# A change to a kernel

A Trainium2 kernel in raw Bass. Each change is traced through the code before it is run; then its result is given, and at the end why.

## The inputs

The reference program's inputs, by name, type and shape:

~~~text
x: float32 [6250, 128]
src: int32 [106250]
dst: int32 [106250]
edge_attr_3: float32 [106250, 3]
edge_attr_64: float32 [106250, 64]
edge_weight: float32 [106250]
L0_gnn_virt_h: float32 [1, 128]
L0_gnn_virt_edge_index: int32 [2, 1]
L0_gnn_Wq: float32 [128, 128]
L0_gnn_bq: float32 [128]
L0_gnn_Wk: float32 [128, 128]
L0_gnn_bk: float32 [128]
L0_gnn_Wv: float32 [128, 128]
L0_gnn_bv: float32 [128]
L1_gnn_W1n: float32 [128, 128]
L1_gnn_b1n: float32 [128]
L1_gnn_W2n: float32 [128, 128]
L1_gnn_b2n: float32 [128]
L1_gnn_W1e: float32 [64, 128]
L1_gnn_b1e: float32 [128]
L1_gnn_W2e: float32 [128, 128]
L1_gnn_b2e: float32 [128]
L1_gnn_gin_eps: float32 []
L1_gnn_rms_w: float32 [128]
L2_gnn_W_up0: float32 [32, 32]
L2_gnn_W_up1: float32 [32, 32]
L2_gnn_mlp_w0: float32 [8, 64]
L2_gnn_mlp_b0: float32 [64]
L2_gnn_mlp_w1: float32 [64, 64]
L2_gnn_mlp_b1: float32 [64]
L2_gnn_mlp_w2: float32 [64, 128]
L2_gnn_mlp_b2: float32 [128]
L2_gnn_W_out0: float32 [64, 32]
L2_gnn_W_out1: float32 [64, 32]
L3_gnn_W_src: float32 [128, 128]
L3_gnn_b_src: float32 [128]
L3_gnn_W_dst: float32 [128, 128]
L3_gnn_b_dst: float32 [128]
L3_gnn_W_v: float32 [128, 128]
L3_gnn_b_v: float32 [128]
~~~

## The kernel

This version passes the check below. Parts that the changes do not touch are left out, as marked.

~~~python
from contextlib import ExitStack
import concourse.bass as bass
from concourse import mybir
P = 128
N_NODES = 6250
N_EDGES = 106250
D = 128
N_TILES = -(-N_NODES // P)
N_CHUNKS = -(-N_EDGES // P)
GROUP = 4
SLOTS = 4
N_GROUPS = -(-(N_CHUNKS + N_TILES - 1) // (GROUP * SLOTS)) * SLOTS
N_ITEMS = GROUP * N_GROUPS
ITEM_TILES = -(-N_ITEMS // P)
ITEMS_PAD = ITEM_TILES * P
BLOCK = 7
N_BLOCKS = N_TILES // BLOCK
assert N_BLOCKS * BLOCK == N_TILES
FULL_TILES = N_NODES // P
REST = N_NODES - FULL_TILES * P
HEADS0, HDIM0 = 8, 16
ED = 64
MUL, NB, RH = 32, 8, 64
SQ3 = 3.0 ** 0.5
AVG = 16.0
FAR = 1 << 20
LOW = -3.0e38
LN_EPS = 1e-5
RMS_EPS = 1.1920929e-07
F32 = mybir.dt.float32
I32 = mybir.dt.int32
ALU = mybir.AluOpType
ACT = mybir.ActivationFunctionType
AX = mybir.AxisListType
DVE_ENGINE = mybir.EngineType.DVE
PE_ENGINE = mybir.EngineType.PE
SP_ENGINE = mybir.EngineType.SP
ds = bass.ds
CLIPPED = "the setup clips tiles and chunks to their tables"
W0 = 128 + HEADS0 + 1
# ... lines 41 to 43 left out
ACC_W = max(W0, W1, W2, W3)
class Counter:
    def __init__(self, sem, by=1):
        self.sem, self.by, self.at, self.per, self.round = sem, by, 0, 0, 0
    def did(self, instruction):
        instruction.then_inc(self.sem, self.by)
        self.at += self.by
        return self, self.at
def wait(engine, *marks):
    last = {}
    for counter, at in marks:
        last[counter] = max(at, last.get(counter, 0))
    for counter, at in last.items():
        engine.wait_ge(counter.sem, counter.round * counter.per + at)
def rounds(nc, counters, engines, n, body, ready):
    for c in counters:
        c.at = c.per = c.round = 0
# ... lines 61 to 63 left out
    with nc.Fori(1, n) as b:
        for c in counters:
            c.round, c.at = b, 0
        for e in engines:
            for c in counters:
                if c.per:
                    e.wait_ge(c.sem, b * c.per)
            e.wait_ge(ready, 1)
        body(b)
    for c in counters:
        assert c.at == c.per
class Phase(ExitStack):
    def __init__(self, nc, tag):
        super().__init__()
        self.nc, self.tag, self.sems = nc, tag, []
    def sb(self, name, shape, dt=F32):
        return self.enter_context(self.nc.sbuf_tensor(f"{self.tag}_{name}", shape, dt))
    def sem(self, name):
        self.sems.append(self.nc.alloc_semaphore(f"{self.tag}_{name}"))
        return self.sems[-1]
    def end(self):
        self.nc.all_engine_barrier()
        self.nc.clear_and_free_semaphores(self.sems)
        self.nc.all_engine_barrier()
class Group:
    def __init__(self, i, slot):
        self.i, self.slot, self.n = i, slot, i * SLOTS + slot
        self.r2 = slot % 2
        self.old = lambda k: not isinstance(self.n, int) or self.n >= k
def pipeline(nc, stages):
    depth = max(lag for lag, _ in stages)
    assert depth <= SLOTS
    def step(i, v):
        for lag, fn in stages:
            u = v - lag
            g = Group(i + u // SLOTS, u % SLOTS)
            if isinstance(g.n, int) and not 0 <= g.n < N_GROUPS:
                continue
            fn(g)
# ... lines 103 to 109 left out
def build(nc, a):
    PE, V, A, G, SP = nc.tensor, nc.vector, nc.scalar, nc.gpsimd, nc.sync
    ENGINES = (PE, V, A, G, SP)
    root = ExitStack()
    def dram(name, shape, dt=F32):
        return nc.dram_tensor(name, shape, dt).ap()
    first_col = dram("dst_heads", [2, ITEMS_PAD], I32)
    item_rows = dram("item_rows", [2, ITEMS_PAD], I32)
    local_d = dram("local_d", [P, ITEMS_PAD])
    local_last_d = dram("local_last_d", [P, ITEMS_PAD])
    src_d = dram("src_d", [P, ITEMS_PAD], I32)
    rhat_d = dram("rhat_d", [P, ITEMS_PAD, 3])
    reset_d = dram("reset_d", [ITEMS_PAD // GROUP, GROUP * P])
    emb_d = dram("emb_d", [ITEMS_PAD // 2, NB, 2, P])
    kv_t = dram("kv_t", [N_TILES * P, 2 * D])
    x1_t = dram("x1_t", [N_TILES * P, D + 1])
    up_t = dram("up_t", [N_TILES * P, D])
    fs_t = dram("fs_t", [N_TILES * P, D])
    fsv_t = dram("fsv_t", [N_TILES * P, 2 * D])
    def by_tile(table):
        return table.rearrange("(t p) d -> p t d", p=P)
    def sb(ctx, name, shape, dt=F32):
        return ctx.enter_context(nc.sbuf_tensor(name, shape, dt))
    x = sb(root, "x", [P, N_TILES, D])
    acc = sb(root, "acc", [P, N_TILES, ACC_W])
    ident = sb(root, "ident", [P, P])
    node_iota = sb(root, "node_iota", [P, P])
    ones_row = sb(root, "ones_row", [1, P])
    tile_of = sb(root, "tile_of", [1, ITEMS_PAD], I32)
    bank = [root.enter_context(nc.psum_tensor(f"bank{i}", [P, 512], F32)) for i in range(8)]
    def counters(ctx):
        return lambda name, by=1: Counter(ctx.sem(name), by)
    def setup():
        with Phase(nc, "set") as ctx:
            make = counters(ctx)
            pe, v, act, g = make("pe"), make("v"), make("act"), make("g")
            dma = lambda name: make(name, 16)
            d_x, d_head, d_items, d_out = dma("d_x"), dma("d_head"), dma("d_items"), dma("d_out")
            d_rows, d_tile = dma("d_rows"), dma("d_tile")
# ... lines 149 to 192 left out
            before = sb(ctx, "before", [P, N_CHUNKS])
            jump = sb(ctx, "jump", [P, N_CHUNKS])
            wait(PE, ident_ready, m0, m)
            for k, (r, lo) in enumerate([(1, 0), (1, 512), (3, 0), (3, 512)]):
                hi = min(lo + 512, N_CHUNKS)
                m = pe.did(PE.matmul(bank[k][:, 0:hi - lo], ones_row[:], row[:, r, lo:hi], start=True, stop=True))
# ... lines 199 to 241 left out
            assert (6 + NB) * ITEMS_PAD <= N_TILES * ACC_W
            reset = sb(ctx, "reset", [P, ITEM_TILES, P])
            tmp = sb(ctx, "tmp", [P, 2, ITEM_TILES, P])
            wait(V, rows_in)
# ... lines 246 to 248 left out
            for q in range(ITEM_TILES):
                m = v.did(V.tensor_scalar(by_item[:, 0, q, :], dst[:, q, 1:P + 1], tile_base[:, q:q + 1], None,
                                          ALU.subtract))
            mb = v.did(V.tensor_tensor(reset[:], dst[:, :, 1:P + 1], dst[:, :, 0:P], ALU.not_equal))
            mc = v.did(V.tensor_tensor(tmp[:, 0], dst[:, :, 1:P + 1], dst[:, :, 2:P + 2], ALU.not_equal))
            wait(V, m, mb, mc)
            m_reset = v.did(V.tensor_scalar(reset[:], reset[:], LOW, None, ALU.mult))
            m = v.did(V.scalar_tensor_tensor(out=tmp[:, 1], in0=by_item[:, 0], scalar=1.0, in1=tmp[:, 0],
                                             op0=ALU.add, op1=ALU.mult))
# ... lines 258 to 276 left out
            wait(SP, m_reset)
            d_out.did(SP.dma_start(reset_d.rearrange("g (i e) -> (g i) e", i=GROUP)
                                   .rearrange("(q p) e -> p q e", p=P), reset[:]))
            table_f = [sb(ctx, f"table{k}", [P, ITEMS_PAD]) for k in range(2)]
            table_src = sb(ctx, "table_src", [P, ITEMS_PAD], I32)
# ... lines 282 to 300 left out
            inside = sb(ctx, "inside", [P, ITEM_TILES, P])
            emb = spare[:, 6 * ITEMS_PAD:(6 + NB) * ITEMS_PAD].rearrange("p (q j e) -> p q j e", q=ITEM_TILES, j=NB)
            mb = v.did(V.tensor_scalar(clipped[:], length[:], 0.0, 1.0, ALU.max, ALU.min))
            m = v.did(V.tensor_scalar(inside[:], length[:], 1.0, NB ** 0.5, ALU.is_le, ALU.mult))
            wait(V, mb, m)
            for j in range(NB):
# ... lines 307 to 311 left out
                wait(V, m)
                m = v.did(V.tensor_tensor(emb[:, :, j, :], tmp[:, 1], inside[:], ALU.mult))
                wait(V, m)
            wait(SP, m)
            half = P // 2
            for q in range(ITEM_TILES):
                for b in range(2):
                    d_out.did(SP.dma_start(emb_d[q * half:(q + 1) * half, :, b, :], emb[b::2, q, :, :]))
            last = (d_out, d_out.at)
            for e in ENGINES:
                wait(e, last, x_in, tile_in)
            ctx.end()
    def node_phase(tag, body, weights=()):
        with Phase(nc, tag) as ctx:
            k = NodePhase(ctx)
            k.load(weights(ctx, k) if weights else [])
            body_fn = body(ctx, k)
            V.memset(k.small[:], 0.0).then_inc(k.ready, 1)
            V.wait_ge(k.ready, 1)
            rounds(nc, k.all, (PE, V, A), N_BLOCKS, body_fn, k.ready)
            for e in ENGINES:
                for c in k.all:
                    e.wait_ge(c.sem, c.per * N_BLOCKS)
            ctx.end()
    class NodePhase:
        def __init__(self, ctx):
            self.ctx, self.sb, self.ready = ctx, ctx.sb, ctx.sem("ready")
            make = counters(ctx)
            self.pe, self.v, self.act = make("pe"), make("v"), make("act")
            self.out = make("out", 16)
            self.w = make("w", 16)
            self.prep = make("prep")
            self.all = [self.pe, self.v, self.act, self.out]
            self.small = ctx.sb("small", [P, 4, BLOCK])
            self.square = ctx.sb("square", [P, BLOCK, D])
        def load(self, pairs):
            for to, of in pairs:
                self.w.did(SP.dma_start(to, of))
            if pairs:
                for e in ENGINES:
                    wait(e, (self.w, self.w.at))
        def prepare(self, engine, instruction):
            wait(engine, self.prep.did(instruction))
        def prepared(self):
            for e in ENGINES:
                wait(e, (self.prep, self.prep.at))
        def then(self, engine, *marks):
            wait(engine, *marks)
            engine.wait_ge(self.ready, 1)
        def transpose(self, of, to, ready, banks):
            wait(PE, *ready)
            done = []
            for n, (lo, hi) in enumerate(((0, 4), (4, BLOCK))):
                for j in range(lo, hi):
                    m = PE.transpose(bank[banks[n]][:, (j - lo) * P:(j - lo + 1) * P], of[:, j, :], ident[:])
                m = self.pe.did(m)
                wait(A, m)
                done.append(self.act.did(A.activation(
                    to[:, lo:hi, :], bank[banks[n]][:, 0:(hi - lo) * P].rearrange("p (t d) -> p t d", d=P),
                    ACT.Copy)))
            return done
        def project(self, pairs, ready, banks):
            wait(PE, *ready)
            out = []
            for n, (lo, hi) in enumerate(((0, 4), (4, BLOCK))):
                for j in range(lo, hi):
                    for k, (xt, w) in enumerate(pairs):
                        m = PE.matmul(bank[banks[n]][:, (j - lo) * P:(j - lo + 1) * P], xt[:, j, :], w,
                                      start=(k == 0), stop=(k == len(pairs) - 1))
                out.append((slice(lo, hi), bank[banks[n]][:, 0:(hi - lo) * P].rearrange("p (t d) -> p t d", d=P),
                            self.pe.did(m)))
            return out
        def moment(self, of, ready, eps, col):
            wait(A, *ready)
            m = self.act.did(A.activation(self.square[:], of, ACT.Square))
            wait(V, m)
# ... lines 388 to 395 left out
            return m
        def layernorm(self, z, to, ready):
            wait(V, *ready)
            m = self.v.did(V.tensor_reduce(self.small[:, 0, :], z, AX.X, ALU.add))
            wait(V, m)
            m = self.v.did(V.tensor_scalar(self.small[:, 0, :], self.small[:, 0, :], 1.0 / D, None, ALU.mult))
            wait(V, m)
            m = self.v.did(V.tensor_tensor(z, z, spread(self.small[:, 0, :]), ALU.subtract))
            m = self.moment(z, [m], LN_EPS, 1)
            wait(V, m)
            return self.v.did(V.tensor_tensor(to, z, spread(self.small[:, 1, :]), ALU.mult))
    def spread(col, width=D):
        return col.unsqueeze(2).to_broadcast([P, col.shape[1], width])
    def tiles_of(row):
        return row.unsqueeze(1).to_broadcast([P, BLOCK, row.shape[1]])
    def vec_row(v):
        return v.rearrange("(a n) -> a n", a=1).to_broadcast([P, v.shape[0]])
    def vec_col(v):
        return v.rearrange("(n a) -> n a", a=1)
    def project0(queries):
        def weights(ctx, k):
            k.wqkv, k.bqkv = k.sb("w3", [P, 3 * D]), k.sb("b3", [P, 3 * D])
            pairs = []
            for n, name in enumerate(("k", "v", "q")):
                pairs.append((k.wqkv[:, n * D:(n + 1) * D], a[f"L0_gnn_W{name}"]))
                pairs.append((k.bqkv[:, n * D:(n + 1) * D], vec_row(a[f"L0_gnn_b{name}"])))
            return pairs
        def make(ctx, k):
            xin, xt, kv = k.sb("xin", [P, BLOCK, D]), k.sb("xt", [P, BLOCK, D]), k.sb("kv", [P, BLOCK, 2 * D])
            def body(b):
                own = ds(b * BLOCK, BLOCK)
                m = k.act.did(A.activation(xin[:], x[:, own, :], ACT.Copy))
                ready = k.transpose(xin, xt, [m], (0, 1))
                done = project3(k, xt, ready, k.wqkv, k.bqkv, kv, queries[:, own, :])
                k.then(SP, *done)
                k.out.did(SP.dma_start(by_tile(kv_t)[:, own, :], kv[:]))
            return body
        node_phase("proj0", make, weights)
    def project3(k, xt, ready, w, bias, first, rest):
        wait(PE, *ready)
        done = []
        for j in range(BLOCK):
            b = 2 + j % 6
            if j >= 6:
                wait(PE, done[2 * (j - 6) + 1])
            m = k.pe.did(PE.matmul(bank[b][:, 0:3 * D], xt[:, j, :], w[:], start=True, stop=True))
            wait(V, m)
            done.append(k.v.did(V.tensor_tensor(first[:, j, :], bank[b][:, 0:2 * D], bias[:, 0:2 * D], ALU.add)))
            done.append(k.v.did(V.tensor_tensor(rest[:, j, :], bank[b][:, 2 * D:3 * D], bias[:, 2 * D:3 * D],
                                                ALU.add)))
        return done
    def after0(inv_root_deg):
        def make(ctx, k):
            z, t1 = k.sb("z", [P, BLOCK, D]), k.sb("t1", [P, BLOCK, D + 1])
            zs = k.sb("zs", [P, 2, BLOCK, HEADS0])
            def body(b):
                own = ds(b * BLOCK, BLOCK)
                m = k.v.did(V.tensor_scalar(zs[:, 0], acc[:, own, D:D + HEADS0], 1e-6, None, ALU.add))
                mb = k.v.did(V.tensor_scalar(k.small[:, 2, :], acc[:, own, D + HEADS0], 1.0, None, ALU.max))
                wait(A, mb)
                ma = k.act.did(A.activation(k.small[:, 3, :], k.small[:, 2, :], ACT.Sqrt))
                wait(V, m, ma)
                m = k.v.did(V.reciprocal(zs[:, 1], zs[:, 0]))
                mr = k.v.did(V.reciprocal(k.small[:, 2, :], k.small[:, 3, :]))
                wait(V, m, mr)
                mi = k.v.did(V.tensor_copy(inv_root_deg[:, own], k.small[:, 2, :]))
                for j in range(BLOCK):
                    m = k.v.did(V.tensor_tensor(
                        z[:, j, :].rearrange("p (h c) -> p h c", h=HEADS0),
                        acc[:, ds(b * BLOCK + j, 1), 0:D].rearrange("p a (h c) -> p (a h) c", h=HEADS0),
                        spread(zs[:, 1, j, :], HDIM0), ALU.mult))
                wait(V, m, mi)
                m = k.v.did(V.tensor_tensor(z[:], z[:], x[:, own, :], ALU.add))
                m = k.layernorm(z[:], x[:, own, :], [m])
                wait(V, m)
                k.v.did(V.tensor_tensor(t1[:, :, 0:D], x[:, own, :], spread(k.small[:, 2, :]), ALU.mult))
                m = k.v.did(V.tensor_copy(t1[:, :, D:D + 1], k.small[:, 2, :].unsqueeze(2)))
                k.then(SP, m)
                k.out.did(SP.dma_start(by_tile(x1_t)[:, own, :], t1[:]))
            return body
        node_phase("after0", make)
    def after1(inv_root_deg):
        def weights(ctx, k):
            k.w2e, k.w1n, k.w2n, k.up = (k.sb(n, [P, D]) for n in ("w2e", "w1n", "w2n", "up"))
            k.b2e, k.b2n, k.rms = (k.sb(n, [P, D]) for n in ("b2e", "b2n", "rms"))
            k.b1n, k.eps = k.sb("b1n", [P, 1]), k.sb("eps", [P, 1])
            k.prepare(G, G.memset(k.up[:], 0.0))
            k.prepared()
            pairs = [(k.w2e[:], a["L1_gnn_W2e"]), (k.w1n[:], a["L1_gnn_W1n"]), (k.w2n[:], a["L1_gnn_W2n"]),
                     (k.b2e[:], vec_row(a["L1_gnn_b2e"])), (k.b2n[:], vec_row(a["L1_gnn_b2n"])),
                     (k.rms[:], vec_row(a["L1_gnn_rms_w"])), (k.b1n[:], vec_col(a["L1_gnn_b1n"])),
                     (k.eps[:], a["gin_eps"].to_broadcast([P, 1])),
                     (k.up[0:MUL, 0:MUL], a["L2_gnn_W_up0"])]
            pairs += [(k.up[MUL + c:P:3, MUL + MUL * c:2 * MUL + MUL * c], a["L2_gnn_W_up1"]) for c in range(3)]
            return pairs
        def make(ctx, k):
# ... lines 492 to 495 left out
            def body(b):
                own = ds(b * BLOCK, BLOCK)
                m = k.act.did(A.activation(h[:], acc[:, own, D + 1:W1], ACT.Copy))
                mx = k.act.did(A.activation(x1[:], x[:, own, :], ACT.Copy))
                mb = k.v.did(V.tensor_copy(k.small[:, 2, :], acc[:, own, D]))
                ready = k.transpose(h, ht, [m], (0, 1))
                wait(V, mb)
                for j in range(BLOCK):
                    m = k.v.did(V.tensor_scalar(z[:, j, :], k.b2e[:], k.small[:, 2, j:j + 1], None, ALU.mult))
                wait(V, m)
                m = k.v.did(V.tensor_tensor(z[:], z[:], acc[:, own, 0:D], ALU.add))
                for part, ps, done in k.project([(ht, k.w2e[:])], ready, (2, 3)):
                    wait(V, m, done)
                    ms = k.v.did(V.tensor_tensor(z[:, part, :], z[:, part, :], ps, ALU.add))
                wait(V, ms)
                m = k.v.did(V.tensor_tensor(z[:], z[:], spread(inv_root_deg[:, own]), ALU.mult))
                wait(V, m, mx)
                m = k.v.did(V.scalar_tensor_tensor(out=h[:], in0=x1[:], scalar=k.eps[:], in1=z[:],
                                                   op0=ALU.mult, op1=ALU.add))
                ready = k.transpose(h, ht, [m], (0, 1))
                wait(PE, *ready)
                hid = []
                for n, (lo, hi) in enumerate(((0, 4), (4, BLOCK))):
                    m = k.pe.did(PE.matmul(bank[4 + n][:, 0:(hi - lo) * P], k.w1n[:],
                                           ht[:, lo:hi, :].rearrange("p t d -> p (t d)"), start=True, stop=True))
                    wait(A, m)
                    hid.append(k.act.did(A.activation(h[:, lo:hi, :].rearrange("p t d -> p (t d)"),
                                                      bank[4 + n][:, 0:(hi - lo) * P], ACT.Relu, bias=k.b1n[:])))
                m = None
                for part, ps, done in k.project([(h, k.w2n[:])], hid, (2, 3)):
                    wait(V, done)
                    ms = k.v.did(V.tensor_tensor(z[:, part, :], ps, x1[:, part, :], ALU.add))
                wait(V, ms)
                m = k.v.did(V.tensor_tensor(z[:], z[:], tiles_of(k.b2n[:]), ALU.add))
                m = k.moment(z[:], [m], RMS_EPS, 2)
                wait(V, m)
                m = k.v.did(V.tensor_tensor(z[:], z[:], spread(k.small[:, 2, :]), ALU.mult))
                wait(V, m)
                m = k.v.did(V.tensor_tensor(z[:], z[:], tiles_of(k.rms[:]), ALU.mult))
                wait(V, m)
                m = k.v.did(V.tensor_tensor(z[:], z[:], x1[:], ALU.add))
                m = k.layernorm(z[:], h[:], [m])
                k.then(A, m)
                mx = k.act.did(A.activation(x[:, own, :], h[:], ACT.Copy))
                ready = k.transpose(h, ht, [m], (0, 1))
                out = []
                for part, ps, done in k.project([(ht, k.up[:])], ready, (2, 3)):
                    wait(V, done)
                    out.append(k.v.did(V.tensor_copy(t2[:, part, :], ps)))
                k.then(SP, *out)
                k.out.did(SP.dma_start(by_tile(up_t)[:, own, :], t2[:]))
            return body
        node_phase("after1", make, weights)
    def after2(at_dst):
        def weights(ctx, k):
            k.raw = k.sb("raw", [P, 2, MUL])
            k.wo = k.sb("wo", [P, 2, D])
            k.w3, k.b3 = k.sb("w3", [P, 3 * D]), k.sb("b3", [P, 3 * D])
            k.prepare(G, G.memset(k.wo[:], 0.0))
            k.prepare(G, G.memset(k.raw[:], 0.0))
            k.prepared()
            pairs = [(k.raw[0:2 * MUL, 0, :], a["L2_gnn_W_out0"]), (k.raw[2 * MUL:P, 0, :], a["L2_gnn_W_out1"]),
                     (k.raw[0:2 * MUL, 1, :], a["L2_gnn_W_out1"]), (k.raw[2 * MUL:P, 1, :], a["L2_gnn_W_out1"])]
            for n, name in enumerate(("src", "v", "dst")):
                pairs.append((k.w3[:, n * D:(n + 1) * D], a[f"W_{name}_t"]))
                pairs.append((k.b3[:, n * D:(n + 1) * D], vec_row(a[f"L3_gnn_b_{name}"])))
            return pairs
        def make(ctx, k):
            scale = (2 * MUL) ** -0.5 / AVG
            k.prepare(V, V.tensor_scalar(k.wo[0:2 * MUL, 0, 0:MUL], k.raw[0:2 * MUL, 0, :], scale, None, ALU.mult))
            for c, (lo, half) in enumerate(((2 * MUL, 0), (0, 1), (2 * MUL, 1))):
                for row, factor in ((lo, scale * SQ3), (lo + MUL, scale)):
                    k.prepare(V, V.tensor_scalar(k.wo[row:row + MUL, half, MUL + c:P:3],
                                                 k.raw[row:row + MUL, half, :], factor, None, ALU.mult))
            k.prepared()
            h, ht, ht2, z, xt = (k.sb(n, [P, BLOCK, D]) for n in ("h", "ht", "ht2", "z", "xt"))
            t3 = k.sb("t3", [P, BLOCK, 2 * D])
            def body(b):
                own = ds(b * BLOCK, BLOCK)
                m = k.act.did(A.activation(h[:], acc[:, own, 0:D], ACT.Copy))
                mb = k.act.did(A.activation(z[:], acc[:, own, D:2 * D], ACT.Copy))
                ready = k.transpose(h, ht, [m], (0, 1)) + k.transpose(z, ht2, [mb], (2, 3))
                for part, ps, done in k.project([(ht, k.wo[:, 0, :]), (ht2, k.wo[:, 1, :])], ready, (4, 5)):
                    wait(V, done)
                    m = k.v.did(V.tensor_tensor(z[:, part, :], ps, x[:, ds(b * BLOCK + part.start,
                                                                         part.stop - part.start), :], ALU.add))
                m = k.layernorm(z[:], h[:], [m])
                k.then(A, m)
                k.act.did(A.activation(x[:, own, :], h[:], ACT.Copy))
                ready = k.transpose(h, xt, [m], (0, 1))
                done = project3(k, xt, ready, k.w3, k.b3, t3, at_dst[:, own, 0:D])
                k.then(SP, *done)
                k.out.did(SP.dma_start(by_tile(fsv_t)[:, own, :], t3[:]))
                k.out.did(SP.dma_start(by_tile(fs_t)[:, own, :], t3[:, :, 0:D]))
            return body
        node_phase("after2", make, weights)
    def maxima(at_dst):
        def make(ctx, k):
            s, r = k.sb("s", [P, BLOCK, D]), k.sb("r", [P, BLOCK, D])
            def body(b):
                own = ds(b * BLOCK, BLOCK)
                m = k.v.did(V.tensor_tensor(s[:], acc[:, own, 0:D], at_dst[:, own, 0:D], ALU.add))
                wait(A, m)
                m = k.act.did(A.activation(r[:], s[:], ACT.Relu, scale=0.8))
                wait(V, m)
                k.v.did(V.scalar_tensor_tensor(out=at_dst[:, own, D:2 * D], in0=s[:], scalar=0.2, in1=r[:],
                                               op0=ALU.mult, op1=ALU.add))
            return body
        node_phase("maxima", make)
    def after3():
        def make(ctx, k):
            z, s, y = (k.sb(n, [P, BLOCK, D]) for n in ("z", "s", "y"))
            def body(b):
                own = ds(b * BLOCK, BLOCK)
                m = k.v.did(V.tensor_scalar(s[:], acc[:, own, D:2 * D], 1e-30, None, ALU.max))
                wait(V, m)
                m = k.v.did(V.reciprocal(z[:], s[:]))
                wait(V, m)
                m = k.v.did(V.tensor_tensor(z[:], z[:], acc[:, own, 0:D], ALU.mult))
                wait(V, m)
                m = k.v.did(V.tensor_tensor(z[:], z[:], x[:, own, :], ALU.add))
                m = k.layernorm(z[:], y[:], [m])
                k.then(A, m)
                k.act.did(A.activation(x[:, own, :], y[:], ACT.Copy))
            return body
        node_phase("after3", make)
        with nc.semaphore("written") as written:
            SP.dma_start(a["out"][0:FULL_TILES * P, :].rearrange("(t p) d -> p t d", p=P),
                         x[:, 0:FULL_TILES, :]).then_inc(written, 16)
            SP.dma_start(a["out"][FULL_TILES * P:N_NODES, :], x[0:REST, FULL_TILES, :]).then_inc(written, 16)
            SP.wait_ge(written, 32)
    class EdgePass:
        def __init__(self, ctx, table, width, sums, local, fixed=()):
            self.ctx, self.sb, self.sem, self.table, self.sums = ctx, ctx.sb, ctx.sem, table, sums
            self.src = self.sb("src", [P, N_ITEMS], I32)
            self.local = self.sb("local", [P, N_ITEMS])
            self.index = self.sb("index", [P, SLOTS, GROUP], I32)
            self.rows = self.sb("rows", [P, SLOTS, GROUP, width])
            self.sel = self.sb("sel", [P, SLOTS, GROUP, P])
            self.s_index = [self.sem(f"index{u}") for u in range(SLOTS)]
            self.s_rows = [self.sem(f"rows{u}") for u in range(SLOTS)]
            self.s_sel = self.sem("sel")
            self.s_sums = self.sem("sums")
            self.s_added = self.sem("added")
            self.s_load = self.sem("load")
            self.loads = 0
            self.zeroed = self.sem("zeroed")
            self.load([(self.src[:], src_d[:, 0:N_ITEMS]), (self.local[:], local[:, 0:N_ITEMS])] + list(fixed))
            G.memset(acc[:, :, 0:sums], 0.0).then_inc(self.zeroed, 1)
            V.wait_ge(self.zeroed, 1)
        def load(self, pairs):
            for to, of in pairs:
                SP.dma_start(to, of).then_inc(self.s_load, 16)
                self.loads += 16
            for e in ENGINES:
                e.wait_ge(self.s_load, self.loads)
        def loaded(self, engine):
            engine.wait_ge(self.s_load, self.loads)
        def gather(self, g, s_free, per=1):
            u = g.slot
            if g.old(SLOTS):
                SP.wait_ge(self.s_rows[u], g.i * 64)
                self.loaded(SP)
            SP.dma_start(self.index[:, u, :], self.src[:, ds(g.n * GROUP, GROUP)]).then_inc(self.s_index[u], 16)
            G.wait_ge(self.s_index[u], (g.i + 1) * 16)
            if g.old(SLOTS):
                G.wait_ge(s_free, (g.n - (SLOTS - 1)) * per)
            self.loaded(G)
            for i in range(GROUP):
                G.indirect_dma_start(out=self.rows[:, u, i, :], out_offset=None, in_=self.table,
                                     in_offset=bass.IndirectOffsetOnAxis(ap=self.index[:, u, i:i + 1], axis=0)
                                     ).then_inc(self.s_rows[u], 16)
        def have_rows(self, engine, g):
            engine.wait_ge(self.s_rows[g.slot], (g.i + 1) * 64)
        def select(self, g):
            if g.old(SLOTS):
                V.wait_ge(self.s_sums, (g.n - (SLOTS - 1)) * GROUP)
            for i in range(GROUP):
                m = V.tensor_scalar(self.sel[:, g.slot, i, :], node_iota[:],
                                    self.local[:, ds(g.n * GROUP + i, 1)], None, ALU.is_equal)
            m.then_inc(self.s_sel, 1)
        def scatter(self, g, parts):
            for i in range(GROUP):
                if g.old(1):
                    PE.wait_ge(self.s_added, (g.n - 1) * GROUP + i + 1)
                for at, rows in parts(i):
                    m = PE.matmul(bank[i][:, at:at + rows.shape[1]], self.sel[:, g.slot, i, :], rows,
                                  start=True, stop=True)
                m.then_inc(self.s_sums, 1)
        def add(self, g):
            tiles = self.tiles(g, DVE_ENGINE)
            for i in range(GROUP):
                V.wait_ge(self.s_sums, g.n * GROUP + i + 1)
                if i or g.old(1):
                    V.wait_ge(self.s_added, g.n * GROUP + i)
                to = acc[:, ds(tiles[i], 1), 0:self.sums]
                V.tensor_tensor(to, to, bank[i][:, 0:self.sums].unsqueeze(1), ALU.add).then_inc(self.s_added, 1)
        def tiles(self, g, engine):
            _, tiles = nc.values_load_multi_w_load_instructions(
                tile_of[0:1, ds(g.n * GROUP, GROUP)], engines=(engine,), min_val=0, max_val=N_TILES - 1,
                skip_runtime_bounds_check_because=CLIPPED)
            return tiles
        def run(self, stages):
            pipeline(nc, stages)
            for e in ENGINES:
                e.wait_ge(self.s_added, N_ITEMS)
            self.ctx.end()
    class Turned:
        def __init__(self, ps, n_bank):
            self.ps, self.bank = ps, n_bank
            self.sel_t = ps.sb("sel_t", [P, 2, GROUP, P])
            self.s_t = ps.sem("t")
            self.s_copied = ps.sem("copied")
        def turn(self, g, s_used):
            PE.wait_ge(self.ps.s_sel, g.n + 1)
            if g.old(1):
                PE.wait_ge(self.s_copied, g.n)
            for i in range(GROUP):
                m = PE.transpose(bank[self.bank][:, i * P:(i + 1) * P], self.ps.sel[:, g.slot, i, :], ident[:])
            m.then_inc(self.s_t, 1)
            A.wait_ge(self.s_t, g.n + 1)
            if g.old(2):
                A.wait_ge(s_used, g.n - 1)
            A.activation(self.sel_t[:, g.r2].rearrange("p i e -> p (i e)"), bank[self.bank][:], ACT.Copy
                         ).then_inc(self.s_copied, 1)
    def quad(b, width=P):
        return bank[b][:, 0:GROUP * width].rearrange("p (i d) -> p i d", i=GROUP)
    def edges0(queries):
        with Phase(nc, "e0") as ctx:
            ps = EdgePass(ctx, kv_t, 2 * D, W0, local_d)
            turned = Turned(ps, 4)
            B_Q, B_S = 5, 6
# ... lines 728 to 737 left out
            def gather(g):
                ps.gather(g, s_msg)
            def front(g):
                ps.select(g)
                turned.turn(g, s_q)
            def scores(g):
# ... lines 744 to 747 left out
                for i in range(GROUP):
                    m = PE.matmul(bank[B_Q][:, i * P:(i + 1) * P], turned.sel_t[:, g.r2, i, :],
                                  queries[:, ds(tiles[i], 1), :].rearrange("p a d -> p (a d)"),
                                  start=True, stop=True)
                m.then_inc(s_q, 1)
                ps.have_rows(V, g)
                V.wait_ge(s_q, g.n + 1)
                if g.old(1):
                    V.wait_ge(s_dots, g.n)
                V.tensor_tensor(prod[:], ps.rows[:, g.slot, :, 0:D], quad(B_Q), ALU.mult).then_inc(s_prod, 1)
                V.wait_ge(s_prod, g.n + 1)
                if g.old(1):
# ... lines 760 to 774 left out
            def sums(g):
                PE.wait_ge(s_msg, g.n + 1)
                ps.scatter(g, lambda i: [(0, msg[:, g.r2, i, :])])
                ps.add(g)
            def message(g):
                V.wait_ge(s_score, 2 * (g.n + 1))
                for i in range(GROUP):
                    m = V.tensor_tensor(msg[:, g.r2, i, 0:D].rearrange("p (h c) -> p h c", c=HDIM0),
                                        ps.rows[:, g.slot, i, D:2 * D].rearrange("p (h c) -> p h c", c=HDIM0),
                                        spread(score[:, i * HEADS0:(i + 1) * HEADS0], HDIM0), ALU.mult)
                m.then_inc(s_msg, 1)
            ps.run([(0, gather), (0, front), (1, scores), (2, sums), (1, message)])
    def edges1():
        with Phase(nc, "e1") as ctx:
            w1 = ctx.sb("w1", [ED + 1, D])
            chunk_of = ctx.sb("chunk", [1, ITEMS_PAD], I32)
            ps = EdgePass(ctx, x1_t, D + 1, W1, local_d,
                          [(w1[0:ED, :], a["L1_gnn_W1e"]),
                           (w1[ED:ED + 1, :], a["L1_gnn_b1e"].rearrange("(a n) -> a n", a=1)),
                           (chunk_of[:], item_rows[1:2, :])])
            attr = ps.sb("attr", [ED + 1, SLOTS, GROUP, P])
            hid = ps.sb("hid", [P, 2, GROUP, D])
            s_attr = [ps.sem(f"attr{u}") for u in range(SLOTS)]
            s_h, s_relu, ones = ps.sem("h"), ps.sem("relu"), ps.sem("ones")
            B_H = (4, 5)
            V.memset(attr[ED:ED + 1, :, :, :], 1.0).then_inc(ones, 1)
            PE.wait_ge(ones, 1)
            def gather(g):
                ps.gather(g, ps.s_sums, GROUP)
                u = g.slot
                if g.old(SLOTS):
                    SP.wait_ge(s_h, g.n - (SLOTS - 1))
                ps.loaded(SP)
                _, chunks = nc.values_load_multi_w_load_instructions(
                    chunk_of[0:1, ds(g.n * GROUP, GROUP)], engines=(SP_ENGINE,), min_val=0, max_val=N_CHUNKS - 1,
                    skip_runtime_bounds_check_because=CLIPPED)
                for i in range(GROUP):
                    SP.dma_start(attr[0:ED, u, i, :], a["attr_rows"][ds(chunks[i], 1), :, :]
                                 .rearrange("a k e -> (a k) e")).then_inc(s_attr[u], 16)
            def hidden(g):
                ps.select(g)
                PE.wait_ge(s_attr[g.slot], (g.i + 1) * 64)
                if g.old(2):
                    PE.wait_ge(s_relu, (g.n - 1) * GROUP)
                for i in range(GROUP):
                    m = PE.matmul(bank[B_H[g.r2]][:, i * P:(i + 1) * P], attr[:, g.slot, i, :], w1[:],
                                  start=True, stop=True)
                m.then_inc(s_h, 1)
                A.wait_ge(s_h, g.n + 1)
                ps.have_rows(A, g)
                if g.old(2):
                    A.wait_ge(ps.s_sums, (g.n - 1) * GROUP)
                for i in range(GROUP):
                    A.activation(hid[:, g.r2, i, :], bank[B_H[g.r2]][:, i * P:(i + 1) * P], ACT.Relu,
                                 scale=ps.rows[:, g.slot, i, D:D + 1]).then_inc(s_relu, 1)
            def sums(g):
                PE.wait_ge(s_relu, (g.n + 1) * GROUP)
                PE.wait_ge(ps.s_sel, g.n + 1)
                ps.have_rows(PE, g)
                ps.scatter(g, lambda i: [(0, ps.rows[:, g.slot, i, :]), (D + 1, hid[:, g.r2, i, :])])
                ps.add(g)
            ps.run([(0, gather), (0, hidden), (1, sums)])
    def edges2():
        with Phase(nc, "e2") as ctx:
# ... lines 839 to 854 left out
            ps = EdgePass(ctx, up_t, D, W2, local_d, fixed)
            emb = ps.sb("emb", [2 * NB, SLOTS, 2 * P])
            h1 = ps.sb("h1", [2 * RH, 2, 2 * P])
            h2 = ps.sb("h2", [RH + 1, 2, 4 * P])
            w1ss = ps.sb("w1ss", [P, GROUP, MUL])
            u_c = ps.sb("u_c", [P, GROUP, 3, MUL])
            u = ps.sb("u", [P, GROUP, MUL])
            msg = ps.sb("msg", [P, 2, GROUP, W2])
            s_emb = [ps.sem(f"emb{n}") for n in range(SLOTS)]
            s_h1, s_silu1, s_h2, s_silu2, s_w, s_dir = (ps.sem(n) for n in
                                                        ("h1", "silu1", "h2", "silu2", "w", "dir"))
            s_w1ss, s_u_c, s_u, s_msg, ones = (ps.sem(n) for n in ("w1ss", "u_c", "u", "msg", "ones"))
            B_H1, B_H2, B_W, B_DIR = 4, 5, 6, 7
            V.memset(h2[RH:RH + 1, :, :], 1.0).then_inc(ones, 1)
            PE.wait_ge(ones, 1)
            def gather(g):
                ps.gather(g, s_msg)
                if g.old(SLOTS):
                    SP.wait_ge(s_h1, g.n - (SLOTS - 1))
                    ps.loaded(SP)
                SP.dma_start(emb[:, g.slot, :],
                             emb_d[ds(g.n * 2, 2), :, :, :].rearrange("a j b e -> (a j) (b e)")
                             ).then_inc(s_emb[g.slot], 16)
            def hidden1(g):
                PE.wait_ge(s_emb[g.slot], (g.i + 1) * 16)
                if g.old(1):
                    PE.wait_ge(s_silu1, g.n)
                PE.matmul(bank[B_H1][:, 0:2 * P], w0[:], emb[:, g.slot, :], start=True, stop=True
                          ).then_inc(s_h1, 1)
                A.wait_ge(s_h1, g.n + 1)
                if g.old(2):
                    A.wait_ge(s_h2, g.n - 1)
                A.activation(h1[:, g.r2, :], bank[B_H1][:, 0:2 * P], ACT.Silu, bias=b0[:]).then_inc(s_silu1, 1)
            def hidden2(g):
                PE.wait_ge(s_silu1, g.n + 1)
                if g.old(1):
                    PE.wait_ge(s_silu2, g.n)
                for h in range(2):
                    m = PE.matmul(bank[B_H2][0:RH, h * 2 * P:(h + 1) * 2 * P], w1[:, h, :], h1[:, g.r2, :], start=True, stop=True)
                m.then_inc(s_h2, 1)
                A.wait_ge(s_h2, g.n + 1)
                if g.old(2):
                    A.wait_ge(s_w, g.n - 1)
                A.activation(h2[0:RH, g.r2, :], bank[B_H2][0:RH, :], ACT.Silu, bias=b1[:]).then_inc(s_silu2, 1)
            def messages(g):
# ... lines 900 to 908 left out
                to = msg[:, g.r2]
                rows = ps.rows[:, g.slot]
                ss, vv = rows[:, :, 0:MUL], rows[:, :, MUL:].rearrange("p i (c k) -> p i c k", c=3)
                turned_to = to[:, :, 2 * MUL:].rearrange("p i (c s k) -> p i c s k", c=3, s=2)
                direction = bank[B_DIR][:, 0:GROUP * 3].rearrange("p (i c) -> p i c", c=3).unsqueeze(3) \
                    .to_broadcast([P, GROUP, 3, MUL])
                def thrice(t):
                    return t.unsqueeze(2).to_broadcast([P, GROUP, 3, MUL])
                if g.old(1):
                    V.wait_ge(s_msg, g.n)
                V.tensor_scalar(bank[B_DIR][:, 0:GROUP * 3], rhat[:, ds(g.n * GROUP, GROUP), :]
                                .rearrange("p i c -> p (i c)"), 1.0, None, ALU.mult).then_inc(s_dir, 1)
                ps.have_rows(V, g)
# ... lines 922 to 935 left out
            def sums(g):
                PE.wait_ge(s_msg, g.n + 1)
                PE.wait_ge(ps.s_sel, g.n + 1)
                ps.scatter(g, lambda i: [(0, msg[:, g.r2, i, :])])
                ps.add(g)
            ps.run([(0, gather), (3, sums), (0, hidden1), (1, hidden2), (2, messages)])
    def edges3_max():
        with Phase(nc, "e3m") as ctx:
            ps = EdgePass(ctx, fs_t, D, D, local_last_d)
            reset = ps.sb("reset", [P, SLOTS, GROUP * P])
            run = ps.sb("run", [P, 2, GROUP * P])
            back = ps.sb("back", [P, 2, GROUP, P])
            s_reset = [ps.sem(f"reset{u}") for u in range(SLOTS)]
            s_f, s_run, s_b, s_back, start = (ps.sem(n) for n in ("f", "run", "b", "back", "start"))
            B_F, B_B = (4, 5), (6, 7)
            V.memset(run[:], LOW).then_inc(start, 1)
            V.wait_ge(start, 1)
            def gather(g):
                ps.gather(g, s_f)
                if g.old(SLOTS):
                    SP.wait_ge(s_run, g.n - (SLOTS - 1))
                    ps.loaded(SP)
                SP.dma_start(reset[:, g.slot, :], reset_d[ds(g.n, 1), :].to_broadcast([P, GROUP * P])
                             ).then_inc(s_reset[g.slot], 16)
            def forward(g):
                ps.have_rows(PE, g)
                if g.old(2):
                    PE.wait_ge(s_run, g.n - 1)
                for i in range(GROUP):
                    m = PE.transpose(bank[B_F[g.r2]][:, i * P:(i + 1) * P], ps.rows[:, g.slot, i, :], ident[:])
                m.then_inc(s_f, 1)
                ps.select(g)
                V.wait_ge(s_f, g.n + 1)
                V.wait_ge(s_reset[g.slot], (g.i + 1) * 16)
                if g.old(1):
                    V.wait_ge(s_run, g.n)
                if g.old(2):
                    V.wait_ge(s_b, g.n - 1)
                V.tensor_tensor_scan(run[:, g.r2, :], reset[:, g.slot, :], bank[B_F[g.r2]][:],
                                     run[:, 1 - g.r2, GROUP * P - 1:GROUP * P], ALU.add, ALU.max
                                     ).then_inc(s_run, 1)
# ... lines 977 to 989 left out
            def sums(g):
                PE.wait_ge(s_back, g.n + 1)
                PE.wait_ge(ps.s_sel, g.n + 1)
                ps.scatter(g, lambda i: [(0, back[:, g.r2, i, :])])
                ps.add(g)
            ps.run([(0, gather), (0, forward), (1, backward), (2, sums)])
    def edges3(at_dst):
        with Phase(nc, "e3") as ctx:
            ps = EdgePass(ctx, fsv_t, 2 * D, W3, local_d)
            turned = Turned(ps, 4)
            B_A, B_M, B_E = 5, 6, 7
# ... lines 1001 to 1005 left out
            def gather(g):
                if g.old(SLOTS):
                    G.wait_ge(s_a, g.n - (SLOTS - 1))
                ps.gather(g, s_msg)
            def front(g):
                ps.select(g)
                turned.turn(g, s_a)
            def scores(g):
# ... lines 1014 to 1018 left out
                for i in range(GROUP):
                    dst_rows = at_dst[:, ds(tiles[i], 1), :].rearrange("p a d -> p (a d)")
                    cols = slice(i * P, (i + 1) * P)
                    PE.matmul(bank[B_A][:, cols], ident[:], ps.rows[:, g.slot, i, 0:D], start=True, stop=False)
                    PE.matmul(bank[B_A][:, cols], turned.sel_t[:, g.r2, i, :], dst_rows[:, 0:D],
                              start=False, stop=True)
# ... lines 1025 to 1045 left out
            def sums(g):
                PE.wait_ge(s_msg, g.n + 1)
                ps.scatter(g, lambda i: [(0, msg[:, g.r2, i, :])])
                ps.add(g)
            def message(g):
                V.wait_ge(s_exp, 2 * (g.n + 1))
                V.tensor_tensor(msg[:, g.r2, :, 0:D], ps.rows[:, g.slot, :, D:2 * D], quad(B_E), ALU.mult
                                ).then_inc(s_msg, 1)
            ps.run([(0, gather), (0, front), (1, scores), (2, sums), (1, message)])
    with root:
        setup()
        with nc.sbuf_tensor("queries", [P, N_TILES, D], F32) as queries:
            project0(queries)
            edges0(queries)
        with nc.sbuf_tensor("inv_root_deg", [P, N_TILES], F32) as inv_root_deg:
# ... lines 1061 to 1064 left out
        with nc.sbuf_tensor("at_dst", [P, N_TILES, 2 * D], F32) as at_dst:
# ... lines 1066 to 1070 left out
_WEIGHTS = ["L0_gnn_Wq", "L0_gnn_bq", "L0_gnn_Wk", "L0_gnn_bk", "L0_gnn_Wv", "L0_gnn_bv",
# ... lines 1072 to 1075 left out
def kernel(**inputs):
# ... lines 1077 to 1082 left out
    def chunks(v, fill):
        v = np.concatenate([v, np.full((pad,) + v.shape[1:], fill, v.dtype)])
        return v.reshape((N_CHUNKS, P) + v.shape[1:])
# ... lines 1086 to 1101 left out
    aps = {name: nc.dram_tensor(f"in_{name}", v.shape, _mybir.dt.from_np(v.dtype), kind="ExternalInput").ap()
           for name, v in arrays.items()}
    aps["out"] = nc.dram_tensor("out_x", (N_NODES, D), F32, kind="ExternalOutput").ap()
# ... lines 1105 to 1108 left out
~~~

## The check

Each version is built for the chip and then run in the instruction-level simulator with its race detector on. The run must end, and the outputs must be finite and agree with the reference within bounds. A version can fail by a data race, a semaphore race, a deadlock, NaN or inf, wrong values, a read of memory that it has not written, or a refusal by the build. The simulator fills memory that was never written with NaN and refuses most reads of bytes that still belong to an earlier tile.

## Change 1, to the kernel above

~~~diff
--- before.py
+++ after.py
@@ -128,6 +128,9 @@
     fsv_t = dram("fsv_t", [N_TILES * P, 2 * D])
     def by_tile(table):
         return table.rearrange("(t p) d -> p t d", p=P)
+    carrier = {e: e.alloc_register(f"carrier{n}") for n, e in enumerate((G, A))}
+    def carry(engine):
+        engine.reg_alu(carrier[engine], carrier[engine], 0, ALU.mult)
     def sb(ctx, name, shape, dt=F32):
         return ctx.enter_context(nc.sbuf_tensor(name, shape, dt))
     x = sb(root, "x", [P, N_TILES, D])
@@ -355,9 +358,6 @@
         def prepared(self):
             for e in ENGINES:
                 wait(e, (self.prep, self.prep.at))
-        def then(self, engine, *marks):
-            wait(engine, *marks)
-            engine.wait_ge(self.ready, 1)
         def transpose(self, of, to, ready, banks):
             wait(PE, *ready)
             done = []
@@ -427,7 +427,7 @@
                 m = k.act.did(A.activation(xin[:], x[:, own, :], ACT.Copy))
                 ready = k.transpose(xin, xt, [m], (0, 1))
                 done = project3(k, xt, ready, k.wqkv, k.bqkv, kv, queries[:, own, :])
-                k.then(SP, *done)
+                wait(SP, *done)
                 k.out.did(SP.dma_start(by_tile(kv_t)[:, own, :], kv[:]))
             return body
         node_phase("proj0", make, weights)
@@ -470,7 +470,7 @@
                 wait(V, m)
                 k.v.did(V.tensor_tensor(t1[:, :, 0:D], x[:, own, :], spread(k.small[:, 2, :]), ALU.mult))
                 m = k.v.did(V.tensor_copy(t1[:, :, D:D + 1], k.small[:, 2, :].unsqueeze(2)))
-                k.then(SP, m)
+                wait(SP, m)
                 k.out.did(SP.dma_start(by_tile(x1_t)[:, own, :], t1[:]))
             return body
         node_phase("after0", make)
@@ -535,14 +535,15 @@
                 wait(V, m)
                 m = k.v.did(V.tensor_tensor(z[:], z[:], x1[:], ALU.add))
                 m = k.layernorm(z[:], h[:], [m])
-                k.then(A, m)
+                wait(A, m)
+                carry(A)
                 mx = k.act.did(A.activation(x[:, own, :], h[:], ACT.Copy))
                 ready = k.transpose(h, ht, [m], (0, 1))
                 out = []
                 for part, ps, done in k.project([(ht, k.up[:])], ready, (2, 3)):
                     wait(V, done)
                     out.append(k.v.did(V.tensor_copy(t2[:, part, :], ps)))
-                k.then(SP, *out)
+                wait(SP, *out)
                 k.out.did(SP.dma_start(by_tile(up_t)[:, own, :], t2[:]))
             return body
         node_phase("after1", make, weights)
@@ -580,11 +581,12 @@
                     m = k.v.did(V.tensor_tensor(z[:, part, :], ps, x[:, ds(b * BLOCK + part.start,
                                                                          part.stop - part.start), :], ALU.add))
                 m = k.layernorm(z[:], h[:], [m])
-                k.then(A, m)
+                wait(A, m)
+                carry(A)
                 k.act.did(A.activation(x[:, own, :], h[:], ACT.Copy))
                 ready = k.transpose(h, xt, [m], (0, 1))
                 done = project3(k, xt, ready, k.w3, k.b3, t3, at_dst[:, own, 0:D])
-                k.then(SP, *done)
+                wait(SP, *done)
                 k.out.did(SP.dma_start(by_tile(fsv_t)[:, own, :], t3[:]))
                 k.out.did(SP.dma_start(by_tile(fs_t)[:, own, :], t3[:, :, 0:D]))
             return body
@@ -615,7 +617,8 @@
                 wait(V, m)
                 m = k.v.did(V.tensor_tensor(z[:], z[:], x[:, own, :], ALU.add))
                 m = k.layernorm(z[:], y[:], [m])
-                k.then(A, m)
+                wait(A, m)
+                carry(A)
                 k.act.did(A.activation(x[:, own, :], y[:], ACT.Copy))
             return body
         node_phase("after3", make)
@@ -649,18 +652,15 @@
                 self.loads += 16
             for e in ENGINES:
                 e.wait_ge(self.s_load, self.loads)
-        def loaded(self, engine):
-            engine.wait_ge(self.s_load, self.loads)
         def gather(self, g, s_free, per=1):
             u = g.slot
             if g.old(SLOTS):
                 SP.wait_ge(self.s_rows[u], g.i * 64)
-                self.loaded(SP)
             SP.dma_start(self.index[:, u, :], self.src[:, ds(g.n * GROUP, GROUP)]).then_inc(self.s_index[u], 16)
             G.wait_ge(self.s_index[u], (g.i + 1) * 16)
             if g.old(SLOTS):
                 G.wait_ge(s_free, (g.n - (SLOTS - 1)) * per)
-            self.loaded(G)
+            carry(G)
             for i in range(GROUP):
                 G.indirect_dma_start(out=self.rows[:, u, i, :], out_offset=None, in_=self.table,
                                      in_offset=bass.IndirectOffsetOnAxis(ap=self.index[:, u, i:i + 1], axis=0)
@@ -802,12 +802,11 @@
             def gather(g):
                 ps.gather(g, ps.s_sums, GROUP)
                 u = g.slot
-                if g.old(SLOTS):
-                    SP.wait_ge(s_h, g.n - (SLOTS - 1))
-                ps.loaded(SP)
                 _, chunks = nc.values_load_multi_w_load_instructions(
                     chunk_of[0:1, ds(g.n * GROUP, GROUP)], engines=(SP_ENGINE,), min_val=0, max_val=N_CHUNKS - 1,
                     skip_runtime_bounds_check_because=CLIPPED)
+                if g.old(SLOTS):
+                    SP.wait_ge(s_h, g.n - (SLOTS - 1))
                 for i in range(GROUP):
                     SP.dma_start(attr[0:ED, u, i, :], a["attr_rows"][ds(chunks[i], 1), :, :]
                                  .rearrange("a k e -> (a k) e")).then_inc(s_attr[u], 16)
@@ -871,8 +870,7 @@
                 ps.gather(g, s_msg)
                 if g.old(SLOTS):
                     SP.wait_ge(s_h1, g.n - (SLOTS - 1))
-                    ps.loaded(SP)
-                SP.dma_start(emb[:, g.slot, :],
+                    SP.dma_start(emb[:, g.slot, :],
                              emb_d[ds(g.n * 2, 2), :, :, :].rearrange("a j b e -> (a j) (b e)")
                              ).then_inc(s_emb[g.slot], 16)
             def hidden1(g):
@@ -954,8 +952,7 @@
                 ps.gather(g, s_f)
                 if g.old(SLOTS):
                     SP.wait_ge(s_run, g.n - (SLOTS - 1))
-                    ps.loaded(SP)
-                SP.dma_start(reset[:, g.slot, :], reset_d[ds(g.n, 1), :].to_broadcast([P, GROUP * P])
+                    SP.dma_start(reset[:, g.slot, :], reset_d[ds(g.n, 1), :].to_broadcast([P, GROUP * P])
                              ).then_inc(s_reset[g.slot], 16)
             def forward(g):
                 ps.have_rows(PE, g)
~~~

### Trace

1. The diff, hunk by hunk.
   - `build`: adds `carrier`, one register each on G and A, and `carry(engine)`, which multiplies that register by 0.
   - `NodePhase.then` is removed. It was `wait(...)` plus `engine.wait_ge(self.ready, 1)`.
   - `project0`, `after0`: `k.then(SP, ...)` becomes `wait(SP, ...)` before the table stores.
   - `after1`, `after2`: A gets `wait` plus `carry(A)`; SP gets a bare `wait`.
   - `after3`: A gets `wait` plus `carry(A)`.
   - `EdgePass.loaded` is removed. In `gather`, SP loses that wait and G gets `carry(G)` in its place.
   - `edges1.gather`: the SP `loaded` wait goes, and the wait on `s_h` moves below the load of `chunks` registers.
   - `edges2.gather`: the `loaded` wait goes, and `SP.dma_start(emb[:, g.slot, :],` moves four columns right.
   - `edges3_max.gather`: the same, for `SP.dma_start(reset[:, g.slot, :], ...`.

2. The carrier register. Does anything read its value as an address or a wait count? Every printed use is inside `carry`, which writes the register back to itself. It touches no SBUF, PSUM or DRAM. Its neighbours on A are `wait(A, m)` before and the activation into `x[:, own, :]` after; on G they are the wait on `s_free` (or on `s_index` for young groups) before and the four indirect DMAs after. A wait is a blocking point in its engine's instruction stream, so a register instruction between it and the next access does not let that access start earlier. The first multiply reads a register that no printed line has set. The Trainium skill does not say how that is treated, and no finding rests on it.

3. Removed waits on `ready`. Could one of them have been the only order on something? `ready` is incremented once, by `V.memset(k.small[:], 0.0).then_inc(k.ready, 1)`. The printed part of `rounds` has every engine execute `e.wait_ge(ready, 1)` at the head of each looped body. The first body's treatment is partly left out. For the data itself, the store in `project0` needs `kv`, and `wait(SP, *done)` keeps the highest V mark of `done`, which covers all 14 vector writes. In `after0`, mark `m` of the last copy into `t1` is the later of two V marks on one counter, so it covers the multiply as well. In `after1`, `out` carries both parts of `t2`. In `after2`, `done` covers `t3`. In `after3`, `m` from `layernorm` covers `y`. None of these relied on `ready` for its producer.

4. Removed waits on `s_load`. In `EdgePass.load`, each engine already runs `e.wait_ge(self.s_load, self.loads)` after all loads were issued, and nothing printed clears the semaphore until `ctx.end()`. The total is fixed after the constructor, because `load` is called once there. So `src`, `local` and the fixed weights are landed before any `gather`, and the later waits for the same value added no data order.

5. `EdgePass.gather`, slot 0. Group 0: `old(4)` is false, SP issues the index DMA, G waits `s_index[0] >= 16`, then issues four gathers that bring `s_rows[0]` to 64. Group 4 (i=1): SP waits `s_rows[0] >= 64` before overwriting `index[:, 0]`; G waits `s_index[0] >= 32` and `s_free >= 1*per`. A middle group, 100 (i=25): SP waits 1600, G waits 416 and 97*per. The last, 219 (slot 3, i=54): SP waits 3456. All kept as before, so the reuse of `index` and `rows` remains guarded.

6. `edges1.gather`, the moved wait. Does reading `chunk_of` before the wait on `s_h` matter? `chunk_of` is a fixed table loaded in the constructor and never rewritten. The wait protects only `attr[0:ED, u, i, :]`, and it still precedes the four attr DMAs. For group 4 it is `s_h >= 1`, after group 0's matmuls. Those attr DMAs remain outside the `if`, so groups 0 to 3 are loaded and PE's `s_attr[slot] >= 64` is met. This one holds.

7. `edges2.gather`, the re-indented DMA. The new text reads:
   `if g.old(SLOTS):`
   `SP.wait_ge(s_h1, g.n - (SLOTS - 1))`
   `SP.dma_start(emb[:, g.slot, :],` ... `.then_inc(s_emb[g.slot], 16)`
   with both statements in the body of the `if`. The continuation lines at the smaller indent lie inside parentheses and do not change this. Is the load still issued for young groups? `self.old = lambda k: not isinstance(self.n, int) or self.n >= k` gives false for integer n = 0, 1, 2, 3. The constants give N_CHUNKS = 831, N_TILES = 49, hence N_GROUPS = 55*4 = 220. The driver of `pipeline` is partly left out, but `step` handles integer group numbers by `isinstance(g.n, int) and not 0 <= g.n < N_GROUPS`, which is how groups before 0 are skipped; group 0 is therefore an integer in the start-up trips. Groups 0 to 3 issue no `emb` DMA.

8. The consumer of those loads. `hidden1` at group 0 runs `PE.wait_ge(s_emb[g.slot], (g.i + 1) * 16)`, that is `s_emb[0] >= 16`. The only printed increment of `s_emb[0]` is the DMA of a slot-0 group. The first such DMA now belongs to group 4. Can group 4's DMA satisfy PE instead? SP at group 4 first waits `s_rows[0] >= 64`, which the four gathers of group 0 meet, and then `SP.wait_ge(s_h1, 4 - 3)`, that is `s_h1 >= 1`. The only printed increment of `s_h1` is `PE.matmul(bank[B_H1][:, 0:2 * P], w0[:], emb[:, g.slot, :], ...).then_inc(s_h1, 1)`, which follows the PE wait in PE's stream. PE waits for SP and SP waits for PE: a closed cycle with `s_emb[0] = 0` and `s_h1 = 0`. It does not depend on timing. No read of unwritten `emb` can happen first, because PE never gets past the wait.

9. `edges3_max.gather`, same form. Groups 0 to 3 issue no `reset` DMA. V at group 0 waits `s_reset[0] >= 16`; SP at group 4 waits `s_run >= 1`, which V's scan produces after that wait. This is a second cycle of the same shape, in a later edge pass by definition order; the calls that place the passes are left out.

10. Weighing. Steps 3 to 6 leave the producer and reuse orders intact. The remaining doubt before the cycle is the builder's view of the added register instructions and of the SP waits standing directly before DMAs with dynamic offsets; no printed line refuses either. Steps 7 and 8 give a fault certain on every schedule: PE stuck at `s_emb[0] >= 16` and SP stuck at `s_h1 >= 1` in `edges2`. The forecast is that the version will not finish, and will fail as a deadlock.

Verdict before the run: it deadlocks (chance of passing: 2 in 100).

### Result

The version deadlocked.

~~~text
DeadlockException: Deadlock detected!
simulate(): machine quiescent with 12 timeline(s) still parked — deadlock:
  Core 0: SP waits for PE, PE waits for SP.
  The program has branches, so an instruction said to be still to come may never run.
  Core 0: SP is stuck at I-5927 (DMACopy, kernel.py:873): e2_h1 (Sem118) is 0 and must be >= 1. PE I-5728 (Matmult, kernel.py:880) would add 1, but PE is stuck at it; 11 more instructions would add to it.
  Core 0: PE is stuck at I-5728 (Matmult, kernel.py:880): e2_emb0 (Sem114) is 0 and must be >= 16. SP I-5927 (DMACopy, kernel.py:873) would add 16, but SP is stuck at it; 1 more instruction would add to it.
  Core 0: DVE is stuck at I-5795 (EventSemaphore, just before kernel.py:924): e2_w (Sem122) is 0 and must be >= 1. PE I-5791 (Matmult, kernel.py:903) would add 1, but comes 13 instructions after I-5728, where PE is stuck; 11 more instructions would add to it.
  Core 0: ACT is stuck at I-5730 (Activation, kernel.py:885): e2_h1 (Sem118) is 0 and must be >= 1. PE I-5728 (Matmult, kernel.py:880) would add 1, but PE is stuck at it; 11 more instructions would add to it.
  Core 0: PL is stuck at I-5915 (RegisterMove, just before kernel.py:665): e2_msg 
~~~

## Trying a fix

Steps 7 and 8 found this fault: PE stands at `e2_emb0` 0 of 16 (line 880), SP at `e2_h1` 0 of 1 (line 873). The message is cut at PL. Both re-indented loads, including step 9's `reset` load, must leave the `if`; their waits stay.

~~~diff
--- before.py
+++ after.py
@@ -871,5 +871,5 @@
                 if g.old(SLOTS):
                     SP.wait_ge(s_h1, g.n - (SLOTS - 1))
-                    SP.dma_start(emb[:, g.slot, :],
+                SP.dma_start(emb[:, g.slot, :],
                              emb_d[ds(g.n * 2, 2), :, :, :].rearrange("a j b e -> (a j) (b e)")
                              ).then_inc(s_emb[g.slot], 16)
@@ -953,5 +953,5 @@
                 if g.old(SLOTS):
                     SP.wait_ge(s_run, g.n - (SLOTS - 1))
-                    SP.dma_start(reset[:, g.slot, :], reset_d[ds(g.n, 1), :].to_broadcast([P, GROUP * P])
+                SP.dma_start(reset[:, g.slot, :], reset_d[ds(g.n, 1), :].to_broadcast([P, GROUP * P])
                              ).then_inc(s_reset[g.slot], 16)
             def forward(g):
~~~

Groups 0 to 3 load `emb` and `reset` again, so slot 0 reaches 16 before PE or V waits for it, and later groups keep their reuse waits. The removed `loaded` waits stay out and `carry` stays in. The run had already reached `edges2`, which speaks for the earlier passes. The remaining risk is a fault in `edges3_max`, `after2`, `edges3` or `after3`, which the deadlock hid. Chance of passing: 88 in 100.

The patched version passed the check.

The run confirms that the version finishes and agrees with the reference; it was not run on a chip. The patch cures the fault and gives up nothing of the change. The two hunks were not run apart, so the `reset` hunk is not proven alone. The forecast's "reaches 16 before PE or V waits for it" is false: either engine may wait first, and the load then releases it. Its list of later passes omits `maxima`; the calls that place these passes are left out, so their order is inferred from the definitions.

## Why change 1 failed

The rule comes from the code: a wait that is not already met can be met only if some increment that it counts can be issued without first needing what comes behind that wait. Before the change, only the reuse wait and `ps.loaded(SP)` stood under `if g.old(SLOTS):`, and the load stood outside it, so the integer groups 0 to 3 issued theirs with no reuse wait.

A chip would hang too (not run): the waits cannot be met, and the Trainium skill's page on debugging hangs names unsatisfiable semaphore waits as a usual cause.

The trace in hindsight. The forecast of the trace was right, and steps 7 and 8 decided it. The counts 831, 49 and 220, and group 219 as slot 3, i=54, SP wait 3456, recompute correctly.

One sentence of step 3 is false: `rounds` puts `e.wait_ge(ready, 1)` only on the engines it is given, and `node_phase` gives it `(PE, V, A)`, so SP has no such wait at the head of the looped body. The forecast does not rest on it, because the step's check of the marks that SP waits for stands without it.

Step 7 leaned on the printed part of `pipeline` for integer start-up groups; the message bears this out. The patched version settles the doubts of steps 2 and 10 for this check: `carry` and the bare SP waits before dynamic-offset DMAs are accepted. Step 9's second cycle was not reached, and the patched version does not have it.

To carry over. When a change touches a conditional or the indentation around it, check which statements the conditional now holds: if a load that must run for every group moves inside it, trace the first groups' consumer wait to its increment.
